# A change to a kernel

A Trainium2 kernel in raw Bass. Each change is traced through the code before it is run; then its result is given, and at the end why.

## The inputs

The reference program's inputs, by name, type and shape:

~~~text
x: float32 [64, 32, 512]
cond_128: float32 [64, 128]
fside_S_0: float32 [32]
L0_cond_W0: float32 [128, 128]
L0_cond_b0: float32 [128]
L0_cond_W1: float32 [128, 128]
L0_cond_b1: float32 [128]
L0_cond_W2: float32 [128, 8]
L0_cond_b2: float32 [8]
L0_cond_weight: float32 [8, 32, 32, 1]
L0_cond_bias_k: float32 [8, 32]
L0_attn_in_proj_w: float32 [10304, 512]
L0_attn_conv_weight: float32 [6144, 4]
L0_attn_conv_bias: float32 [6144]
L0_attn_dt_bias: float32 [64]
L0_attn_A_log: float32 [64]
L0_attn_D: float32 [64]
L0_attn_norm_weight: float32 [4096]
L0_attn_out_proj_w: float32 [512, 4096]
L0_cond2_weight: float32 [32, 8, 9]
L0_cond2_c_weight: float32 [32, 128]
L0_ffn_weight: float32 [512, 512]
L0_ffn_bias: float32 [512]
L0_ffn_centroids: float32 [64, 512]
L0_ffn_assignments: int32 [512]
~~~

## The kernel

This version passes the check below. Parts that the changes do not touch are left out, as marked.

~~~python
from contextlib import ExitStack
import concourse.bass as bass
from concourse import mybir
from concourse.alu_op_type import AluOpType as ALU
F32 = mybir.dt.float32
FR = mybir.dt.float32r
I32 = mybir.dt.int32
ACT = mybir.ActivationFunctionType
AX = mybir.AxisListType
NT = 16
NS = 32
RW = 3
# ... lines 13 to 19 stand in the diff
PP, PT, PG, PY, PO = (0, 1, 2), 6, 3, (4, 5), (7, 7, 5, 4)
SEG = (7, 4)
TB = ((PO[2], PT), (PT, PO[0]))
FB = ((SEG[0], PY[0]), (SEG[0], PY[1]))
BLOCK_AT = {0: 1, 15: 2, 16: 3}
TURNED = {0: 0, 1: 1, 16: 2, 17: 3}
class Signal:
    def __init__(self, sem, events=(0,), step=1):
        self.sem = sem
        self.value = {event: step * (n + 1) for n, event in enumerate(events)}
# ... lines 30 to 33 left out
    def wait_ge(self, signal, event=0):
        value = signal.value[event]
        if self.passed.get(signal, 0) < value:
            self.engine.wait_ge(signal.sem, value)
            self.passed[signal] = value
def bc(a, *shape):
    return a.to_broadcast(list(shape))
def f(a):
    return a.bitcast(F32)
def who(n):
    return n // 16, (n % 16) // 2, n % 2
# ... lines 45 to 48 left out
def before(n, i, back=2):
    return divmod(4 * n + i - back, 4)
# ... lines 51 to 57 stand in the diff
            return ctx.enter_context(nc.sbuf_tensor(name, shape, dt))
        def signal(name, events=(0,), step=1):
            return Signal(ctx.enter_context(nc.semaphore("s_" + name)), events, step)
        acc = sb("acc", [128, NT, 512])
        xh = sb("xh", [128, 4, 1024], FR)
        xl = sb("xl", [128, 4, 1024], FR)
        wh = sb("wh", [128, 10, 512], FR)
        wl = sb("wl", [128, 10, 512], FR)
        oh = sb("oh", [128, 4, 512], FR)
# ... lines 67 to 75 stand in the diff
        dr = sb("dr", [128, 256])
        dtt = sb("dtt", [128, 8, 64])
        rw = sb("rw", [128, RW, 512])
        ro = sb("ro", [128, RO, 512])
        pb = sb("pb", [128, 576])
        xb = sb("xb", [128, 160], FR)
        cb = sb("cb", [128, 2, 512])
        big = sb("big", [128, 9216])
# ... lines 84 to 90 stand in the diff
        ysum = sb("ysum", [128, 256])
        vr = sb("vr", [128, 4])
        rs = sb("rs", [128, 4])
        mh = sb("mh", [128, 2])
        C = sb("C", [128, C_END])
        P = sb("P", [128, P_END])
        AW = sb("AW", [128, NT, 32])
        bd2 = sb("bd", [128, 3, 128])
        ab2 = sb("ab", [128, 3, 128], FR)
        sm = sb("sm", [64, 64])
        scol = sb("scol", [128, 1])
        w4 = sb("w4", [128, 3, 32])
        cxb = sb("cxb", [128, 4, NT])
# ... lines 104 to 111 stand in the diff
        Mb = big[:, 6144:7168].rearrange("p (b h q t) -> p b h q t", b=2, h=8, q=2)
        Bs = big[:, 8192:8704]
# ... lines 114 to 120 stand in the diff
        W0, W1, eT, W2 = gin_t[:, 0:128], gin_t[:, 128:256], gin_t[:, 256:320], gin_t[:, 320:328]
        h1, h2 = yg[:, 0:64], yg[:, 64:128]
# ... lines 123 to 163 left out
        turns = [(n, m) for n in range(NS) for m in range(10)]
        conved = [(n, m) for n in range(NS) for m in range(6)]
        groups = [(n, g[-1]) for n in range(NS) for g in sums(n)]
        blocks = range(4)
# ... lines 168 to 174 left out
        ld_bf, ld_as = signal("ld_bf", step=16), signal("ld_as", step=16)
# ... lines 176 to 182 stand in the diff
        mix_pool = signal("mxp", [(c, k) for c in range(1, 4) for k in (8, 4, 2, 1)])
        mix_prod, mix_w = signal("mxt", range(2)), signal("awt", range(2))
        cx_pe, cx_ok, w4_ok = signal("cx"), signal("cxm", range(3)), signal("w4")
        wd_hi, wd_lo, rate_in, rate = signal("wd"), signal("wdl"), signal("al", range(2)), signal("rate")
        bd_ok, ab_ok = signal("bd", range(NT)), signal("ab", range(NT))
        X_ok, x_hi, x_lo = signal("X", range(NT)), signal("xh", range(NT)), signal("xl", range(NT))
# ... lines 189 to 195 stand in the diff
        o_lo = signal("o_lo", [(u, j) for u in range(16) for j in range(4)])
# ... lines 197 to 204 stand in the diff
        y_ok, yg_ok, yq_ok = signal("y", tiles), signal("yg", tiles), signal("yq", tiles)
        y_hi, y_lo, ys1, ys2 = signal("yh", tiles), signal("yl", tiles), signal("ys1", tiles), signal("ys2", tiles)
        S_ok, var_ok, rs_ok = signal("S", groups), signal("var", groups), signal("rs", groups)
        O_ok, acc_ok = signal("O", tiles), signal("acc", tiles)
# ... lines 209 to 216 left out
        top, top_neg, f_exp, f_rec = signal("fm", range(NT)), signal("fn", range(NT)), signal("se", range(NT)), signal("frc", range(NT))
# ... lines 218 to 223 left out
        def sync_program(e):
            sp = Once(e)
            e.dma_start(gin_t, gin).then_inc(ld_g.sem, 16)
            e.dma_start(P[:, :], prm).then_inc(ld_p.sem, 16)
            e.dma_start(C[:, :], cst).then_inc(ld_c.sem, 16)
# ... lines 229 to 237 left out
            e.dma_start(Lt[:, 512:1024], ctxw).then_inc(ld_cx.sem, 16)
            for c in range(1, 4):
                e.dma_start(acc[:, 4 * c:4 * c + 4, :], x[4 * c:4 * c + 4].rearrange("t p d -> p t d")).then_inc(ld_x[c].sem, 16)
            def load_w(u, m):
                q = 10 * u + m
                sp.wait_ge(w_lo, divmod(q - RW, 10))
                sp.wait_ge(w_hi, divmod(q - RW, 10))
                e.dma_start(rw[:, q % RW, :], w_in[10 * (u % 8) + m]).then_inc(ld_w[q % RW].sem, 16)
            def load_o(u, j):
                q = 4 * u + j
                if q >= RO:
# ... lines 249 to 254 stand in the diff
            def load_G(T):
                sp.wait_ge(x2_out[T // 4], 4 * (T // 4) + 3)
                if T < 8:
                    sp.wait_ge(proj_ok, (END, 3))
                else:
                    sp.wait_ge(conv_ok, T // 4 - 2)
                src = bass.AP(x2s.tensor, T * 128 * 512, [[128, 128], [32 * 512, 4], [1, 128]])
                e.dma_start(G_quad(T // 4)[:, T % 4], src).then_inc(ld_G[T // 4].sem, 16)
            def store(T, done):
                sp.wait_ge(done, T)
                e.dma_start(out[T], acc[:, T, :]).then_inc(stored.sem, 16)
            for m in range(RW, 10):
                load_w(0, m)
# ... lines 268 to 276 stand in the diff
            sp.wait_ge(w_lo, (15, 9))
            for k in (0, 1):
                e.dma_start(raws[k], w_ffn[k]).then_inc(ld_f[k].sem, 16)
            sp.wait_ge(o_lo, (15, 3))
            e.dma_start(raws[2], w_ffn[2]).then_inc(ld_f[2].sem, 16)
            for T in range(8):
                load_G(T)
            sp.wait_ge(silu_ok, (END, 5))
            e.dma_start(raws[3], w_ffn[3]).then_inc(ld_f[3].sem, 16)
            e.dma_start(bB, b_ffn).then_inc(ld_bf.sem, 16)
            sp.wait_ge(M_ok, (END, 3))
            e.dma_start(asi, asg).then_inc(ld_as.sem, 16)
# ... lines 289 to 298 left out
            sp.wait_ge(stored, order_out[-1])
        def tensor_program(e):
            pe = Once(e)
            def keep_busy(times):
                pe.wait_ge(ones)
                for _ in range(times):
# ... lines 305 to 311 stand in the diff
                if T == 0:
# ... lines 313 to 317 left out
                else:
                    pe.wait_ge(x_lo, {5: 1, 6: 2, 7: 4}.get(T, T - 1))
                if n >= 1:
                    pe.wait_ge(dtx_ok, (n - 1, 3))
                e.matmul(PS[:, bank, :].rearrange("p (k t) -> p k t", k=4), onr,
                         bc(ab2[:, T % 3, :].rearrange("p (k t) -> p k t", k=1), 128, 4, 128), start=True, stop=False)
                for k in range(4):
                    mm = e.matmul(PS[:, bank, 128 * k:128 * k + 128], acc[:, T, 128 * k:128 * k + 128], bd,
                                  start=False, stop=(k == 3))
                mm.then_inc(X_ok.sem, 1)
            def dt_product(b):
                a = 512 * (b % 2)
                pe.wait_ge(wd_hi)
                pe.wait_ge(wd_lo)
                pe.wait_ge(x_lo, 4 * b + 3)
                if b == 0:
                    pe.wait_ge(x_lo, 0)
                else:
                    pe.wait_ge(dtx_ok, ({1: 0, 2: 15, 3: 16}[b], 1))
                i = 0
                for k in range(4):
                    for w, v in ((wdh, xh), (wdh, xl), (wdl, xh)):
                        mm = e.matmul(PS[0:64, PT, :], w[:, 64 * k:64 * k + 64], v[:, k, a:a + 512], start=(i == 0), stop=(i == 11))
# ... lines 341 to 353 stand in the diff
                u, q, a = n // 2, 10 * n + m, 512 * (n % 2)
                pe.wait_ge(w_hi, (u, m))
                pe.wait_ge(w_lo, (u, m))
                pe.wait_ge(x_lo, 4 * (2 * half + tb) + 3)
# ... lines 358 to 363 left out
                elif q == 2:
                    pe.wait_ge(x_lo, 3)
                i = 0
                for k in range(4):
                    for w, v in ((wh, xh), (wh, xl), (wl, xh)):
                        mm = e.matmul(PS[:, proj_bank(n, m), :], w[:, m, 128 * k:128 * k + 128], v[:, k, a:a + 512],
# ... lines 370 to 391 stand in the diff
                    if n == 0:
                        pe.wait_ge(d_max, (0, 1))
                        pe.wait_ge(x_lo, 7)
                    else:
                        pe.wait_ge(dtx_ok, (n - 1, 3))
                        pe.wait_ge(acc_ok, (n - 1, 2))
                    if n in BLOCK_AT and n >= 1:
# ... lines 399 to 405 stand in the diff
                    a = 128 * (2 * r + i)
                    for j in range(4):
                        for v in (0, 1):
                            p, c = slice(64 * v, 64 * v + 64), 256 * i + 64 * j
                            mm = e.transpose(PS[:, TB[r][v], c:c + 64], xs[p, j, a:a + 128], ident[p, 64 * v:64 * v + 64])
                mm.then_inc(T_ok.sem, 1)
            def G_all(n):
# ... lines 413 to 417 left out
                for i in range(4):
                    for q in range(4):
                        a = 128 * i + 32 * q
                        mm = e.matmul(PS[32 * q:32 * q + 32, PG, 32 * i:32 * i + 32], Bs[:, a:a + 32], Cs[:, a:a + 32],
                                      start=True, stop=True)
                mm.then_inc(G_ok.sem, 1)
            def Y(n, i):
                r = i % 2
                pe.wait_ge(M_ok, (n, i))
                pe.wait_ge(dtx_ok, (n, i))
# ... lines 428 to 434 stand in the diff
                    else:
                        pe.wait_ge(x_lo, 7)
                for h in range(8):
                    for q in range(2):
                        c, p, a = 64 * (h % 2), slice(64 * q, 64 * q + 64), 256 * r + 64 * (h // 2)
                        mm = e.matmul(PS[c:c + 64, PY[q], a:a + 64], dtx[p, r, 64 * h:64 * h + 64], Mb[p, r, h], start=True, stop=True)
                mm.then_inc(Y_ok.sem, 1)
            def S(n, group):
# ... lines 443 to 452 left out
                else:
                    pe.wait_ge(var_ok, (n, group[0] - 1))
                    if n == END:
                        pe.wait_ge(acc_ok, (n, 0))
                for i in group:
                    mm = e.matmul(PS[:, S_bank(n, i), 256 + i:257 + i], yss[:, i, :], C[:, C_ONE:C_ONE + 1], start=True, stop=True)
                mm.then_inc(S_ok.sem, 1)
            def O(n, i):
# ... lines 461 to 473 left out
                for j in range(4):
                    for v, w in ((yh, oh), (yh, ol), (yl, oh)):
                        mm = e.matmul(PS[:, O_bank(n, i), :], v[:, r, 128 * j:128 * j + 128], w[:, j, :], start=(q == 0), stop=(q == 11))
                        q += 1
                mm.then_inc(O_ok.sem, 1)
            def context():
                pe.wait_ge(ld_cx)
                pe.wait_ge(G_masked, 0)
                for g in range(4):
                    mm = e.matmul(PS[:, PG, 256 + 64 * g:320 + 64 * g], Lt[:, 512 + 128 * g:640 + 128 * g], eT, start=True, stop=True)
                mm.then_inc(cx_pe.sem, 1)
            def stage(n):
                b = BLOCK_AT.get(n)
                for m in range(10):
# ... lines 488 to 501 left out
                    if n and m in (1, 3, 4, 5):
                        i = (1, 3, 4, 5).index(m)
                        O(n - 1, i)
                        if i != 1:
# ... lines 506 to 515 stand in the diff
                        Y(n, 1)
            def conv2(c):
# ... lines 518 to 525 left out
                for a in (1, 0, 2):
                    lo, hi = (1, 128) if a == 0 else (0, 128) if a == 1 else (0, 127)
                    for k in range(4):
                        for b in range(4):
                            g = (b + k) % 4
                            p = slice(32 * g, 32 * g + 32)
                            mm = e.matmul(PS[32 * b:32 * b + 32, g, :].rearrange("p (t j) -> p t j", t=4)[:, :, lo:hi], w4[p, a, :],
                                          G_quad(c)[p, :, b, lo + a - 1:hi + a - 1], start=(a == 1), stop=(a == 2))
                mm.then_inc(conv_ok.sem, 1)
            def turn(T):
# ... lines 536 to 541 left out
                for g in range(4):
                    mm = e.transpose(turned[:, g], xs[:, T % 4, 128 * g:128 * g + 128], ident)
                mm.then_inc(x3t.sem, 1)
            def ffn(T, c):
# ... lines 546 to 560 left out
                for k in range(4):
                    for v, w in ((True, fh), (True, fl), (False, fh)):
                        mm = e.matmul(PS[:, ffn_bank(T, c), 0:288], x3_slot(v, T)[:, 128 * k:128 * k + 128],
# ... lines 564 to 614 left out
            e.matmul(PS[:, PT, :], csel, ohf, start=True, stop=True).then_inc(rsel2_ok.sem, 1)
            for T in range(LATE + 1, NT):
                ffn(T, 0)
        def scalar_program(e):
            act = Once(e)
            def split_w_hi(u, m):
# ... lines 621 to 624 left out
                e.copy(wh[:, m, :], rw[:, q % RW, :]).then_inc(w_hi.sem, 1)
            def split_o_hi(u, j):
                q, c = 4 * u + j, P_NW + 4 * (u % 8) + j
                act.wait_ge(ld_o[q % RO], (u, j))
                if u >= 1:
                    act.wait_ge(O_ok, (2 * u - 1, 3))
                e.mul(oh[:, j, :], ro[:, q % RO, :], P[:, c:c + 1]).then_inc(o_hi.sem, 1)
            def mixed_hi(T):
                a = 128 * (T % 8)
                act.wait_ge(X_ok, T)
                e.copy(xh[:, :, a:a + 128], PS[:, X_bank(T), :].rearrange("p (k t) -> p k t", k=4)).then_inc(x_hi.sem, 1)
            def dt_first(b):
                bias = P[0:64, P_DTB:P_DTB + 1]
# ... lines 638 to 643 stand in the diff
                    e.activation(da[64 * r:64 * r + 64, :], PS[0:64, PT, 256 * r:256 * r + 256], ACT.Abs, bias=bias).then_inc(d_abs.sem, 1)
                for r in range(2):
                    e.activation(pb[64 * r:64 * r + 64, 0:256], PS[0:64, PT, 256 * r:256 * r + 256], ACT.Relu,
                                 bias=bias).then_inc(d_max.sem, 1)
                act.wait_ge(d_abs, (b, 1))
# ... lines 649 to 658 stand in the diff
                if m < 6:
# ... lines 660 to 676 left out
            def silu(n, m):
                act.wait_ge(tap, (n, m, 2))
                if m < 2:
                    if n >= 1:
                        act.wait_ge(G_ok, n - 1)
                    dst = (Bs, Cs)[m]
                else:
# ... lines 684 to 688 left out
                    dst = xs[:, m - 2, :]
                e.activation(dst, cb[:, (6 * n + m) % 2, :], ACT.Silu).then_inc(silu_ok.sem, 1)
            def scale_x(n, j):
                half, g, tb = who(n)
# ... lines 693 to 695 left out
                    act.wait_ge(y_ok, (n - 1, 3))
# ... lines 697 to 708 stand in the diff
                    act.wait_ge(cx_ok, 2)
                else:
                    act.wait_ge(ys1, before(n, i, 1))
# ... lines 712 to 718 stand in the diff
            def stage(n):
                b = BLOCK_AT.get(n)
                for m in range(10):
# ... lines 722 to 730 left out
                    if b is not None and m == 9:
# ... lines 732 to 735 left out
                    if m == 6 and n in TURNED:
                        dt_turned(TURNED[n])
                    if n == 0 and m < 6:
                        split_w_hi(0, m + 4)
                    if 1 <= m <= 6 and m != 2:
# ... lines 741 to 748 stand in the diff
                    if m in (7, 8):
# ... lines 750 to 754 left out
                    if b is not None and 2 <= m <= 5:
# ... lines 756 to 766 left out
            def x3_high(T):
                act.wait_ge(x3t, T)
                if T >= LATE:
                    act.wait_ge(O_ok, (END, 3))
# ... lines 771 to 823 left out
        def vector_program(e):
# ... lines 825 to 847 left out
            def mixed_lo(T):
                a = 128 * (T % 8)
                src = PS[:, X_bank(T), :].rearrange("p (k t) -> p k t", k=4)
# ... lines 851 to 863 left out
            def dt_series(b, first, last):
                d, x_ = dt_max, dt_x
                for k in range(first, last):
# ... lines 867 to 869 left out
                    else:
# ... lines 871 to 874 left out
                        dve.wait_ge(d_step, (b, k - 1))
# ... lines 876 to 881 left out
                        elif k == 4:
                            op = e.tensor_scalar(dr[:, :], x_, ATANH[4], None, ALU.mult)
                        elif k < 8:
                            op = e.scalar_tensor_tensor(out=dr[:, :], in0=dr[:, :], scalar=ATANH[8 - k], in1=x_, op0=ALU.add, op1=ALU.mult)
                        elif k == 8:
                            op = e.scalar_tensor_tensor(out=x_, in0=dr[:, :], scalar=ATANH[0], in1=x_, op0=ALU.add, op1=ALU.mult)
                        elif k == 9:
                            op = e.scalar_tensor_tensor(out=dr[:, :], in0=x_, scalar=1.0, in1=da[:, :], op0=ALU.add, op1=ALU.mult)
                        elif k == 10:
                            op = e.scalar_tensor_tensor(out=dr[:, :], in0=dr[:, :], scalar=2.0, in1=d, op0=ALU.mult, op1=ALU.add)
                        else:
# ... lines 893 to 904 stand in the diff
                e.scalar_tensor_tensor(out=ol[:, j, :], in0=ro[:, q % RO, :], scalar=P[:, c:c + 1], in1=f(oh[:, j, :]),
                                       op0=ALU.mult, op1=ALU.subtract).then_inc(o_lo.sem, 1)
            def taps(n, m):
                half, g, tb = who(n)
# ... lines 909 to 912 left out
                for i, d in enumerate((1, 2, 3)):
                    if i:
                        dve.wait_ge(tap, (n, m, i - 1))
                    e.scalar_tensor_tensor(out=cv[:, :, d:32], in0=pv[:, :, 0:32 - d],
                                           scalar=P[:, P_CW + 4 * c + 3 - d:P_CW + 4 * c + 4 - d],
                                           in1=cv[:, :, d:32], op0=ALU.mult, op1=ALU.add).then_inc(tap.sem, 1)
            def G_mask(n):
                dve.wait_ge(G_ok, n)
                if n >= 1:
                    dve.wait_ge(M_ok, (n - 1, 3))
                e.tensor_tensor(gmt[:, :, :].rearrange("p i (q t) -> p i q t", q=2),
                                bc(PS[:, PG, 0:128].rearrange("p (i o t) -> p i o t", i=4, o=1), 128, 4, 2, 32),
                                bc(C[:, C_GM:C_GM + 64].rearrange("p (o q t) -> p o q t", o=1, q=2), 128, 4, 2, 32),
                                ALU.mult).then_inc(G_masked.sem, 1)
            def scale_turned(n, i):
                half, g, tb = who(n)
                r, b0 = i % 2, TB[i // 2][0]
                dve.wait_ge(T_ok, (n, i | 1))
                dve.wait_ge(dt_ok, 2 * half + tb)
                if (n, i) >= (0, 2):
                    dve.wait_ge(Y_ok, before(n, i))
                e.tensor_tensor(dtx[:, r, :].rearrange("p (j v c) -> p j v c", j=4, v=2),
                                PS[:, b0:b0 + 2, 256 * r:256 * r + 256].rearrange("p v (j c) -> p j v c", j=4),
                                bc(dtt[:, 4 * tb + i, 8 * g:8 * g + 8].rearrange("p (j v o) -> p j v o", j=4, v=2), 128, 4, 2, 64),
                                ALU.mult).then_inc(dtx_ok.sem, 1)
# ... lines 938 to 944 stand in the diff
            def y_out(n, i):
# ... lines 946 to 962 left out
                e.tensor_tensor(ygb[r].rearrange("p (j t) -> p j t", j=4), y[:, r, :].rearrange("p (j t) -> p j t", j=4),
                                gate[:, :, a:a + 128], ALU.mult).then_inc(yg_ok.sem, 1)
# ... lines 965 to 970 left out
            def add_out(n, i):
                half, g, tb = who(n)
# ... lines 973 to 980 left out
            def stage(n):
                b = BLOCK_AT.get(n)
                series = {0: (0, {1: (0, 2), 2: (2, 4), 3: (4, 7), 4: (7, 9), 5: (9, 12)})}.get(n)
                for m in range(10):
# ... lines 985 to 1013 left out
                    elif m == 3:
# ... lines 1015 to 1024 stand in the diff
                        dt_series(0, *((0, 2), (2, 4), (4, 7), (7, 9), (9, 12))[m - 1])
                    if b is not None and m == 9:
# ... lines 1027 to 1034 stand in the diff
                        split_o_lo(n // 2, m - 6)
                    if b is not None and 2 <= m <= 5:
                        mixed_lo(4 * b + m - 2)
            def x3_low(T):
                dve.wait_ge(x3_hi, T)
                e.tensor_tensor(x3_slot(False, T), PS[:, PT, :], f(x3_slot(True, T)), ALU.subtract).then_inc(x3_lo.sem, 1)
# ... lines 1041 to 1049 left out
            def ffn_rows(T):
# ... lines 1051 to 1076 left out
                if T < APART:
                    e.tensor_scalar(d, d, qs[:, T:T + 1], None, ALU.mult).then_inc(res_ok.sem, 1)
                else:
                    e.scalar_tensor_tensor(out=d, in0=d, scalar=qs[:, T:T + 1], in1=acc[:, T, :],
                                           op0=ALU.mult, op1=ALU.add).then_inc(res_ok.sem, 1)
            def choose(T):
                d = spots[T]
                if T >= LATE:
                    dve.wait_ge(ff_ok, (T, 0))
                    dve.wait_ge(late_sum, T)
                    e.scalar_tensor_tensor(out=d[:, 0:288], in0=PS[:, ffn_bank(T, 0), 0:288], scalar=qs[:, T:T + 1],
                                           in1=d[:, 0:288], op0=ALU.mult, op1=ALU.add).then_inc(dense_ok.sem, 1)
# ... lines 1089 to 1095 left out
            e.memset(mh[:, :], -0.5).then_inc(half_neg.sem, 1)
            e.memset(Lt[:, 0:512], 1.0).then_inc(fill.sem, 1)
# ... lines 1098 to 1105 stand in the diff
            dve.wait_ge(soft, 0)
            e.tensor_reduce(nm1, lg, AX.X, ALU.max, negate=True).then_inc(soft.sem, 1)
# ... lines 1108 to 1110 left out
            e.tensor_scalar(att, eb, rc1, None, ALU.mult).then_inc(soft.sem, 1)
            dve.wait_ge(soft, 3)
            e.tensor_tensor(attx, bc(att.rearrange("p (o k) -> p o k", o=1), 64, 16, 8),
                            bc(C[0:64, C_T16:C_T16 + 16].rearrange("p (t o) -> p t o", o=1), 64, 16, 8), ALU.mult).then_inc(soft.sem, 1)
# ... lines 1115 to 1117 left out
            e.tensor_copy(attT.rearrange("p (u b) -> p u b", u=2),
                          bc(PS[0:8, PY[1], 0:64].rearrange("p (u b) -> p u b", u=1), 8, 2, 64)).then_inc(mix_out.sem, 1)
# ... lines 1120 to 1125 left out
            e.tensor_tensor(agb[64:128, :], PS[64:128, PG, 64:96], f(agb[64:128, :]), ALU.subtract).then_inc(mix_out.sem, 1)
# ... lines 1127 to 1174 left out
            e.tensor_scalar(csel, bc(sm[:, 40:41], 64, 128), 0.01, None, ALU.is_gt).then_inc(cols_ok.sem, 1)
# ... lines 1176 to 1178 left out
        def gpsimd_program(e):
            pool = Once(e)
            def mixing_weights(c):
# ... lines 1182 to 1184 left out
                e.tensor_tensor(tmp, bc(attr[:, 4 * c:4 * c + 4, :].rearrange("p t (o k) -> p t o k", o=1), 128, 4, 32, 8),
                                bc(wb.rearrange("p (u o) k -> p u o k", u=1), 128, 4, 32, 8), ALU.mult).then_inc(mix_pool.sem, 1)
                for k in (4, 2, 1):
                    dst = tmp[:, :, :, 0:k] if k > 1 else AW[:, 4 * c:4 * c + 4, :].rearrange("p t (o k) -> p t o k", k=1)
                    pool.wait_ge(mix_pool, (c, 2 * k))
                    e.tensor_tensor(dst, tmp[:, :, :, 0:k], tmp[:, :, :, k:2 * k], ALU.add).then_inc(mix_pool.sem, 1)
            def split_w_lo(u, m):
# ... lines 1192 to 1210 stand in the diff
                    pool.wait_ge(ys2, before(n, i, 1))
# ... lines 1212 to 1216 left out
            def y_low(n, i):
                r = i % 2
                pool.wait_ge(y_hi, (n, i))
                e.tensor_tensor(yl[:, r, :], ygb[r], f(yh[:, r, :]), ALU.subtract).then_inc(y_lo.sem, 1)
            def rstd(n, group):
# ... lines 1222 to 1224 left out
                if n >= 1:
                    pool.wait_ge(acc_ok, (n - 1, group[-1]))
                e.tensor_tensor(rs[:, a:b], vr[:, a:b], bc(mh[:, 0:1], 128, b - a), ALU.pow).then_inc(rs_ok.sem, 1)
            def stage(n):
                for m in range(10):
                    if n:
# ... lines 1231 to 1235 left out
                        if m == 3:
# ... lines 1237 to 1244 stand in the diff
                        y_low(n - 1, 3)
# ... lines 1246 to 1249 left out
            def late_base(T):
                d, row = spots[T], qs[:, T:T + 1]
                pool.wait_ge(q_ok, T)
                e.tensor_tensor(d[:, 0:288], bB[:, 0:288], bc(row, 128, 288), ALU.mult).then_inc(late_bias.sem, 1)
                pool.wait_ge(dense_ok, (T, 1))
                e.tensor_tensor(d[:, 288:512], d[:, 288:512], bc(row, 128, 224), ALU.mult).then_inc(late_dense.sem, 1)
                pool.wait_ge(late_bias, T)
                pool.wait_ge(late_dense, T)
                pool.wait_ge(acc_ok, last_acc(T))
                e.tensor_tensor(d, d, acc[:, T, :], ALU.add).then_inc(late_sum.sem, 1)
            def finish_apart(T):
# ... lines 1261 to 1264 left out
                e.tensor_tensor(d, d, rows, ALU.mult).then_inc(apart_sel.sem, 1)
# ... lines 1266 to 1296 left out
def kernel(x, cond_128, fside_S_0, L0_cond_W0, L0_cond_b0, L0_cond_W1, L0_cond_b1, L0_cond_W2, L0_cond_b2,
# ... lines 1298 to 1303 left out
    A = np.asarray
# ... lines 1305 to 1324 left out
    cwp = np.stack([cw[c:c + 128] for c in cc], axis=1).reshape(128, 192)
    cbp = np.stack([cb[c:c + 128] for c in cc], axis=1)
    Dp = np.repeat(A(L0_attn_D), 64).reshape(32, 128).T
    nw = A(L0_attn_norm_weight).reshape(32, 128).T
    dtb = np.tile(A(L0_attn_dt_bias), 2)[:, None]
    alog = np.tile(A(L0_attn_A_log), 2)[:, None]
    prm = cat([cwp, cbp, Dp, nw, A(L0_cond_b0)[:, None], A(L0_cond_b1)[:, None], dtb, alog, np.tile(A(fside_S_0).reshape(4, 8).T, (16, 1))], axis=1)
    p = np.arange(128)
    s = p % 32
    seq = p // 32
# ... lines 1335 to 1341 stand in the diff
    tap = 4 * (q // 32)[None, :] + (p % 4)[:, None] - (q % 32 // 8)[None, :]
    cst[:, C_WM:C_WM + 96] = (tap >= 0) & (tap <= 8)
# ... lines 1344 to 1350 stand in the diff
    cst[:, C_E2:C_E2 + 64] = p[:, None] % 64 == b[None, :]
    w2 = A(L0_cond2_weight)
    cw4 = w2[(8 * seq[:, None] + (q % 8)[None, :]), (s // 4)[:, None], np.clip(tap, 0, 8)]
    ctxw = cat([np.tile(A(L0_cond2_c_weight)[8 * g:8 * g + 8].T, (1, 16)) for g in range(4)], axis=1)
    w_ffn = cat([A(L0_ffn_weight)[by_phase].T, A(L0_ffn_centroids).T], axis=1)[by_phase].reshape(4, 128, 576)
    b_ffn = np.tile(cat([A(L0_ffn_bias)[by_phase], np.zeros(64, np.float32)])[None, :], (128, 1))
    asg = np.tile(A(L0_ffn_assignments)[by_phase][None, :], (64, 1))
    arrays = dict(x=xa, emb=embT, gin=gin, b2=b2, wbank=wbank, biask=A(L0_cond_bias_k), w_in=w_in, w_dt=w_dt, w_out=w_out,
                  prm=prm, cst=cst, cw4=cw4, ctxw=ctxw, w_ffn=w_ffn, b_ffn=b_ffn, asg=asg)
    nc = bacc.Bacc("TRN2", target_bir_lowering=False, num_devices=1, dynamic_dma_scratch_size=1024)
    maps, args = {}, []
    for name, a in arrays.items():
        a = np.ascontiguousarray(a)
        maps[f"in_{name}"] = a
# ... lines 1365 to 1370 stand in the diff
~~~

## The check

Each version is built for the chip and then run in the instruction-level simulator with its race detector on. The run must end, and the outputs must be finite and agree with the reference within bounds. A version can fail by a data race, a semaphore race, a deadlock, NaN or inf, wrong values, a read of memory that it has not written, or a refusal by the build. The simulator fills memory that was never written with NaN and refuses most reads of bytes that still belong to an earlier tile.

## Change 1, to the kernel above

~~~diff
--- before.py
+++ after.py
@@ -13,7 +13,7 @@
 RO = 2
 LATE, APART = 10, 4
 END = NS - 1
-C_ID, C_U, C_GM, C_WM, C_ONE, C_R, C_V, C_B4, C_T16, C_IOTA, C_E2, C_END = 0, 128, 256, 384, 512, 640, 768, 800, 804, 820, 821, 885
+C_ID, C_GM, C_WM, C_ONE, C_R, C_EQ, C_B4, C_T16, C_IOTA, C_E2, C_END = 0, 128, 192, 288, 416, 544, 576, 580, 596, 597, 661
 P_CW, P_CB, P_D, P_NW, P_B0, P_B1, P_DTB, P_AL, P_FS, P_END = 0, 192, 240, 272, 304, 305, 306, 307, 308, 312
 ATANH = (0.3333333366025886, 0.19999853166420317, 0.14296178984803795, 0.10853288028800023, 0.11612164156967222)
 GELU_IN = 128 + 128 + 64 + 8
@@ -51,7 +51,7 @@
 def last_acc(T):
     return 16 * (T // 8) + 14 + (T // 4) % 2, T % 4
 def adaln_attn_ffn_kernel(nc, x, emb, gin, b2, wbank, biask, w_in, w_dt, w_out, prm, cst, cw4, ctxw,
-                          w_ffn, b_ffn, asg, x2s, out):
+                          w_ffn, b_ffn, asg, x2s, rates, out):
     ctx = ExitStack()
     with ctx:
         def sb(name, shape, dt=F32):
@@ -67,9 +67,8 @@
         ol = sb("ol", [128, 4, 512], FR)
         yh = sb("yh", [128, 2, 512], FR)
         yl = sb("yl", [128, 2, 512], FR)
-        uf = sb("uf", [128, 128], FR)
-        ah = sb("ah", [128, 8, 64], FR)
-        al = sb("al", [128, 8, 64], FR)
+        dab = sb("dab", [128, 1024])
+        diag = sb("diag", [128, 1024])
         wdh = sb("wdh", [128, 256], FR)
         wdl = sb("wdl", [128, 256], FR)
         da = sb("da", [128, 256])
@@ -84,7 +83,6 @@
         dtx = sb("dtx", [128, 2, 512])
         Lt = sb("Lt", [128, 1024])
         gmt = sb("gmt", [128, 4, 64])
-        csel = sb("csel", [64, 128])[:, :]
         y = sb("y", [128, 2, 512])
         yq = sb("yq", [128, 512])
         yg = sb("yg", [128, 512])
@@ -104,8 +102,6 @@
         s4 = sb("s4", [128, 8])
         qs = sb("qs", [128, NT])
         PS = ctx.enter_context(nc.psum_tensor("PS", [128, 8, 512], F32))
-        avh = yh[:, :, :].rearrange("p b t -> p (b t)")
-        avl = yl[:, :, :].rearrange("p b t -> p (b t)")
         xs = big[:, 0:2048].rearrange("p (j t) -> p j t", j=4)
         gate = big[:, 2048:4096].rearrange("p (j t) -> p j t", j=4)
         xsd = big[:, 4096:6144].rearrange("p (j t) -> p j t", j=4)
@@ -114,7 +110,7 @@
         Cs = big[:, 8704:9216]
         ygb = (yg[:, :], big[:, 7680:8192])
         yss = big[:, 7168:7680].rearrange("p (i t) -> p i t", i=4)
-        pmx = gmt[:, 2, :]
+        pmx, csel = gmt[:, 2, :], dab[0:64, 0:128]
         ident = C[:, C_ID:C_ID + 128]
         onr, agb = xb[:, 0:128], xb[:, 128:160]
         gin_t = y[:, 0, 0:GELU_IN]
@@ -176,7 +172,7 @@
         ld_G = [signal(f"ld_G{c}", range(4 * c, 4 * c + 4), 16) for c in range(4)]
         x2_out = [signal(f"x2_out{c}", range(4 * c, 4 * c + 4), 16) for c in range(4)]
         half_neg, fill, ones, table = signal("mh"), signal("fill"), signal("ones"), signal("table")
-        uf_ok = signal("uf", range(2))
+        onr_ok, diag_ok = signal("onr"), signal("diag")
         mlp, mlp_act = signal("mlp", range(3)), signal("mlpa", range(2))
         soft, soft_exp = signal("sx", range(5)), signal("sxe")
         mix, mix_out = signal("mix", range(3)), signal("mx", range(4))
@@ -189,7 +185,9 @@
         D_ok, d_abs, d_max = signal("D", blocks), *(signal(k, [(b, r) for b in blocks for r in range(2)]) for k in ("dv", "dre"))
         d_exp, d_step = signal("de", blocks), signal("dch", [(b, k) for b in blocks for k in range(11)])
         d_done, DT_ok = signal("dsp", blocks), signal("DT", blocks)
-        dt_ok, a_hi, a_lo = signal("dtt", blocks), signal("ah", blocks), signal("alo", blocks)
+        dt_ok, rate_exp, rate_zero = signal("dtt", blocks), signal("rx", blocks), signal("rz", blocks)
+        rate_out = [signal(f"ro{b}", range(16), 16) for b in blocks]
+        ld_rate = signal("ld_rate", range(NS), 64)
         w_hi = signal("w_hi", [(u, m) for u in range(16) for m in range(10)])
         w_lo = signal("w_lo", [(u, m) for u in range(16) for m in range(10)])
         o_hi = signal("o_hi", [(u, j) for u in range(16) for j in range(4)])
@@ -197,8 +195,7 @@
         proj_ok, evac_ok = signal("proj", turns), signal("ev", turns)
         tap, silu_ok = signal("tap", [(n, m, i) for n, m in conved for i in range(3)]), signal("silu", conved)
         xsd_ok = signal("xsd", tiles)
-        av_hi, av_lo = signal("avh", range(NS)), signal("avl", range(NS))
-        seg_ok, L_ok = signal("seg", [(n, r) for n in range(NS) for r in range(2)]), signal("L", [(n, r) for n in range(NS) for r in range(2)])
+        L_ok = signal("L", range(NS))
         T_ok = signal("T", [(n, i) for n in range(NS) for i in (1, 3)])
         G_ok, G_masked = signal("G", range(NS)), signal("Gm", range(NS))
         dtx_ok, M_ok, Y_ok = signal("dtx", tiles), signal("M", tiles), signal("Y", tiles)
@@ -249,6 +246,23 @@
                     sp.wait_ge(o_lo, divmod(q - RO, 4))
                     sp.wait_ge(o_hi, divmod(q - RO, 4))
                 e.dma_start(ro[:, q % RO, :], w_out[4 * (u % 8) + j]).then_inc(ld_o[q % RO].sem, 16)
+            def store_rate(b):
+                sp.wait_ge(rate_zero, b)
+                for r in range(2):
+                    for i in range(2):
+                        for q in range(4):
+                            dst = bass.AP(rates.tensor, b * 32768 + 1024 * q + 256 * (2 * r + i), [[4096, 8], [32, 8], [1, 32]])
+                            a = 128 * i + 32 * q
+                            e.dma_start(dst, da[64 * r:64 * r + 64, a:a + 32]).then_inc(rate_out[b].sem, 16)
+            def load_rate(n):
+                half, g, tb = who(n)
+                b = 2 * half + tb
+                sp.wait_ge(rate_out[b], 15)
+                if n >= 1:
+                    sp.wait_ge(L_ok, n - 1)
+                for q in range(4):
+                    src = bass.AP(rates.tensor, b * 32768 + g * 4096 + 1024 * q, [[0, 32], [1, 1024]])
+                    e.dma_start(dab[32 * q:32 * q + 32, :], src).then_inc(ld_rate.sem, 16)
             def store_x2(T):
                 sp.wait_ge(acc_ok, last_acc(T))
                 e.dma_start(x2s[T], acc[:, T, :]).then_inc(x2_out[T // 4].sem, 16)
@@ -268,9 +282,19 @@
             for u in range(16):
                 for j in range(4):
                     load_o(u, j)
+                    if u % 8 == 0 and j == 2:
+                        store_rate(u // 4)
+                        load_rate(2 * u)
+                if u % 8:
+                    load_rate(2 * u + 1)
                 if u < 15:
                     for m in range(10):
                         load_w(u + 1, m)
+                if u % 8 == 0:
+                    store_rate(u // 4 + 1)
+                    load_rate(2 * u + 1)
+                if u % 8 != 7:
+                    load_rate(2 * u + 2)
                 if u == 8:
                     for T in range(8):
                         store_x2(T)
@@ -305,7 +329,7 @@
                     e.matmul(PS[:, PP[0], :], yh[:, 0, 0:128], yh[:, 0, :], start=True, stop=True)
             def mix_tile(T, n):
                 bd, bank = bd2[:, T % 3, :], X_bank(T)
-                pe.wait_ge(uf_ok, 0)
+                pe.wait_ge(onr_ok)
                 pe.wait_ge(bd_ok, T)
                 pe.wait_ge(ab_ok, T)
                 pe.wait_ge(ld_x0[T] if T < 4 else ld_x[T // 4])
@@ -341,13 +365,13 @@
                         i += 1
                 mm.then_inc(D_ok.sem, 1)
             def dt_turn(b, n):
-                pe.wait_ge(d_done, b)
+                pe.wait_ge(d_step, (b, 10))
                 if n:
                     pe.wait_ge(acc_ok, (n - 1, 1))
                 else:
                     pe.wait_ge(x_lo, 5)
-                for i, src in enumerate((dr[:, 0:128], dr[:, 128:256], da[:, 0:128], da[:, 128:256])):
-                    mm = e.transpose(PS[:, SEG[0], 128 * i:128 * i + 128], src, ident)
+                for i in range(2):
+                    mm = e.transpose(PS[:, SEG[0], 128 * i:128 * i + 128], dr[:, 128 * i:128 * i + 128], ident)
                 mm.then_inc(DT_ok.sem, 1)
             def proj(n, m):
                 half, g, tb = who(n)
@@ -370,22 +394,6 @@
                                       start=(i == 0), stop=(i == 11))
                         i += 1
                 mm.then_inc(proj_ok.sem, 1)
-            def decay_sums(n):
-                pe.wait_ge(av_hi, n)
-                pe.wait_ge(av_lo, n)
-                pe.wait_ge(uf_ok, 1)
-                if n == 0:
-                    pe.wait_ge(a_lo, 0)
-                for r in range(2):
-                    if r == 0 and n - 1 in BLOCK_AT:
-                        pe.wait_ge(a_hi, BLOCK_AT[n - 1])
-                        pe.wait_ge(a_lo, BLOCK_AT[n - 1])
-                    if n >= 1:
-                        pe.wait_ge(acc_ok, (n - 1, 1 + 2 * r))
-                    else:
-                        pe.wait_ge(x_lo, 5 + 2 * r)
-                    e.matmul(PS[:, SEG[r], :], uf[:, :], avh[:, 512 * r:512 * r + 512], start=True, stop=False)
-                    e.matmul(PS[:, SEG[r], :], uf[:, :], avl[:, 512 * r:512 * r + 512], start=False, stop=True).then_inc(seg_ok.sem, 1)
             def turn_x(n, r):
                 if r == 0:
                     pe.wait_ge(silu_ok, (n, 5))
@@ -399,7 +407,8 @@
                         pe.wait_ge(x_lo, 4 * BLOCK_AT[n] + 3)
                 else:
                     pe.wait_ge(dtx_ok, (n, 1))
-                    pe.wait_ge(L_ok, (n, 0))
+                    if n in TURNED:
+                        pe.wait_ge(dt_ok, TURNED[n])
                     if n in BLOCK_AT:
                         pe.wait_ge(d_max, (BLOCK_AT[n], 1))
                 for i in (0, 1):
@@ -428,7 +437,6 @@
                 if i == 2:
                     pe.wait_ge(y_ok, (n, 1))
                 if i == 0:
-                    pe.wait_ge(L_ok, (n, 1))
                     pe.wait_ge(dtx_ok, (n, 1))
                     if n >= 1:
                         pe.wait_ge(acc_ok, (n - 1, 3))
@@ -506,10 +514,8 @@
                             S(n - 1, {0: (0,), 2: (1, 2), 3: (3,)}[i])
                     if m == 7:
                         turn_x(n, 0)
-                    if m == 8:
-                        decay_sums(n)
-                        if b is not None:
-                            dt_product(b)
+                    if m == 8 and b is not None:
+                        dt_product(b)
                     if m == 9:
                         turn_x(n, 1)
                         Y(n, 0)
@@ -638,6 +644,7 @@
                 act.wait_ge(D_ok, b)
                 if b >= 1:
                     act.wait_ge(DT_ok, b - 1)
+                    act.wait_ge(rate_out[b - 1], 15)
                 else:
                     act.wait_ge(mix, 2)
                 for r in range(2):
@@ -649,10 +656,11 @@
                 e.activation(dt_x, da[:, :], ACT.Exp, scale=-1.0).then_inc(d_exp.sem, 1)
             def dt_turned(b):
                 a = 4 * (b % 2)
-                dt, av = (PS[:, SEG[0], k:k + 256].rearrange("p (i r c) -> p i r c", i=2, r=2) for k in (0, 256))
+                act.wait_ge(d_done, b)
+                e.activation(da[:, :], da[:, :], ACT.Exp).then_inc(rate_exp.sem, 1)
                 act.wait_ge(DT_ok, b)
-                e.copy(dtt[:, a:a + 4, :].rearrange("p (r i) c -> p i r c", r=2), dt).then_inc(dt_ok.sem, 1)
-                e.copy(ah[:, a:a + 4, :].rearrange("p (r i) c -> p i r c", r=2), av).then_inc(a_hi.sem, 1)
+                e.copy(dtt[:, a:a + 4, :].rearrange("p (r i) c -> p i r c", r=2),
+                       PS[:, SEG[0], 0:256].rearrange("p (i r c) -> p i r c", i=2, r=2)).then_inc(dt_ok.sem, 1)
             def evac(n, m):
                 half, g, tb = who(n)
                 act.wait_ge(proj_ok, (n, m))
@@ -697,12 +705,6 @@
                 else:
                     act.wait_ge(mix_pool, (3, 1))
                 e.mul(xsd[:, j, :], xs[:, j, :], P[:, c:c + 1]).then_inc(xsd_ok.sem, 1)
-            def expo(n):
-                for r in range(2):
-                    act.wait_ge(seg_ok, (n, r))
-                    if n >= 1:
-                        act.wait_ge(M_ok, (n - 1, 3))
-                    e.activation(Lt[:, 512 * r:512 * r + 512], PS[:, SEG[r], :], ACT.Exp).then_inc(L_ok.sem, 1)
             def y_square(n, i):
                 act.wait_ge(y_ok, (n, i))
                 if (n, i) == (0, 0):
@@ -712,7 +714,6 @@
                 e.activation(yq[:, :], y[:, i % 2, :], ACT.Square).then_inc(yq_ok.sem, 1)
             def y_high(n, i):
                 act.wait_ge(yg_ok, (n, i))
-                act.wait_ge(seg_ok, (n, 1))
                 if (n, i) >= (0, 2):
                     act.wait_ge(O_ok, before(n, i))
                 e.copy(yh[:, i % 2, :], ygb[i % 2]).then_inc(y_hi.sem, 1)
@@ -741,8 +742,6 @@
                         silu(n, m - 1)
                     if n and m == 3:
                         y_high(n - 1, 3)
-                    if m == 8:
-                        expo(n)
                     if m == 6:
                         scale_x(n, 0)
                         scale_x(n, 1)
@@ -893,12 +892,11 @@
                             e.tensor_scalar(da[:, :], dr[:, :], scol[:, :], -120.0, ALU.mult, ALU.max).then_inc(d_done.sem, 1)
                             continue
                     op.then_inc(d_step.sem, 1)
-            def dt_turned(b):
-                a = 4 * (b % 2)
-                dve.wait_ge(a_hi, b)
-                e.tensor_tensor(al[:, a:a + 4, :].rearrange("p (r i) c -> p i r c", r=2),
-                                PS[:, SEG[0], 256:512].rearrange("p (i r c) -> p i r c", i=2, r=2),
-                                f(ah[:, a:a + 4, :].rearrange("p (r i) c -> p i r c", r=2)), ALU.subtract).then_inc(a_lo.sem, 1)
+            def decays(n):
+                dve.wait_ge(ld_rate, n)
+                if n == 0:
+                    dve.wait_ge(diag_ok)
+                e.tensor_tensor_scan(Lt[:, :], dab[:, :], diag[:, :], 0.0, ALU.mult, ALU.max).then_inc(L_ok.sem, 1)
             def split_o_lo(u, j):
                 q, c = 4 * u + j, P_NW + 4 * (u % 8) + j
                 dve.wait_ge(o_hi, (u, j))
@@ -938,7 +936,7 @@
             def decayed(n, i):
                 if (n, i) >= (0, 2):
                     dve.wait_ge(Y_ok, before(n, i))
-                dve.wait_ge(L_ok, (n, i // 2))
+                dve.wait_ge(L_ok, n)
                 dve.wait_ge(G_masked, n)
                 e.tensor_tensor(Mb[:, i % 2], bc(Lt[:, 256 * i:256 * i + 256].rearrange("p (h o t) -> p h o t", h=8, o=1), 128, 8, 2, 32),
                                 bc(gmt[:, i, :].rearrange("p (o q t) -> p o q t", o=1, q=2), 128, 8, 2, 32), ALU.mult).then_inc(M_ok.sem, 1)
@@ -1015,10 +1013,14 @@
                         G_mask(n)
                     if n == 0 and m == 6:
                         side_inputs()
+                        e.tensor_copy(diag[:, :].rearrange("p (a t) -> p a t", a=32),
+                                      bc(C[:, C_EQ:C_EQ + 32].rearrange("p (a t) -> p a t", a=1), 128, 32, 32)).then_inc(diag_ok.sem, 1)
+                    if m == (9 if n in TURNED else 7):
+                        decays(n)
                     if m == 8:
                         scale_turned(n, 0)
                         scale_turned(n, 1)
-                    if m == 9:
+                    if m == (9 if n in TURNED else 8):
                         decayed(n, 0)
                         decayed(n, 1)
                     if n == 0 and 1 <= m <= 5:
@@ -1027,8 +1029,6 @@
                         dt_series(b, 0, 2)
                     if n - 1 in BLOCK_AT and m in (4, 5):
                         dt_series(BLOCK_AT[n - 1], *((2, 7), (7, 12))[m - 4])
-                    if m == 6 and n in TURNED:
-                        dt_turned(TURNED[n])
                     if m < 6:
                         taps(n, m)
                     if n % 2 == 0 and m >= 6:
@@ -1098,8 +1098,7 @@
             dve.wait_ge(fill)
             e.tensor_copy(yh[:, 0, :], Lt[:, 0:512]).then_inc(ones.sem, 1)
             dve.wait_ge(ld_c)
-            e.tensor_copy(onr, C[:, C_ONE:C_ONE + 128]).then_inc(uf_ok.sem, 1)
-            e.tensor_copy(uf[:, :], C[:, C_U:C_U + 128]).then_inc(uf_ok.sem, 1)
+            e.tensor_copy(onr, C[:, C_ONE:C_ONE + 128]).then_inc(onr_ok.sem, 1)
             dve.wait_ge(mlp, 2)
             dve.wait_ge(ld_b2)
             e.tensor_tensor(lg, PS[0:64, PT, 0:8], b2t, ALU.add).then_inc(soft.sem, 1)
@@ -1192,19 +1191,9 @@
                 q = 10 * u + m
                 pool.wait_ge(w_hi, (u, m))
                 e.tensor_tensor(wl[:, m, :], rw[:, q % RW, :], f(wh[:, m, :]), ALU.subtract).then_inc(w_lo.sem, 1)
-            def decays(n):
-                half, g, tb = who(n)
-                b = 2 * half + tb
-                pool.wait_ge(dt_ok, b)
-                pool.wait_ge(a_hi, b)
-                pool.wait_ge(a_lo, b)
-                if n >= 1:
-                    pool.wait_ge(O_ok, (n - 1, 3))
-                for src, dst, done in ((ah, avh, av_hi), (al, avl, av_lo)):
-                    e.tensor_tensor(dst.rearrange("p (i h t) -> p i h t", i=4, h=8),
-                                    bc(f(src[:, 4 * tb:4 * tb + 4, 8 * g:8 * g + 8]).rearrange("p i (h o) -> p i h o", o=1), 128, 4, 8, 32),
-                                    bc(C[:, C_V:C_V + 32].rearrange("p (a b t) -> p a b t", a=1, b=1), 128, 4, 8, 32),
-                                    ALU.mult).then_inc(done.sem, 1)
+            def first_rates(b):
+                pool.wait_ge(rate_exp, b)
+                e.memset(da[:, :].rearrange("p (a t) -> p a t", t=32)[:, :, 0], 0.0).then_inc(rate_zero.sem, 1)
             def y_sum(n, i):
                 pool.wait_ge(yq_ok, (n, i))
                 if (n, i) >= (0, 1):
@@ -1237,8 +1226,8 @@
                             y_sum(n - 1, 2)
                             y_low(n - 1, 2)
                             y_sum(n - 1, 3)
-                    if m == 6:
-                        decays(n)
+                    if m == 6 and n in TURNED:
+                        first_rates(TURNED[n])
                     if n == 0 and m < 6:
                         split_w_lo(0, m + 4)
                     if n and m == 3:
@@ -1335,7 +1324,6 @@
     same = seq[:, None] == seq[None, :]
     cst = np.zeros((128, C_END), np.float32)
     cst[:, C_ID:C_ID + 128] = np.eye(128)
-    cst[:, C_U:C_U + 128] = same & (p[:, None] > p[None, :])
     t = np.arange(64)
     cst[:, C_GM:C_GM + 64] = (t[None, :] // 32 == seq[:, None] % 2) & (t[None, :] % 32 >= s[:, None])
     q = np.arange(96)
@@ -1344,7 +1332,7 @@
     cst[:, C_ONE:C_ONE + 128] = 1.0
     b = np.arange(64)
     cst[:64, C_R:C_R + 128] = (b[:, None] % 4) == seq[None, :]
-    cst[:, C_V:C_V + 32] = s[:, None] <= np.arange(32)[None, :]
+    cst[:, C_EQ:C_EQ + 32] = s[:, None] == np.arange(32)[None, :]
     cst[:, C_B4:C_B4 + 4] = seq[:, None] == np.arange(4)[None, :]
     cst[:64, C_T16:C_T16 + 16] = (b[:, None] // 4) == np.arange(16)[None, :]
     cst[:, C_IOTA] = p
@@ -1365,6 +1353,7 @@
         args.append(nc.dram_tensor(f"in_{name}", a.shape, mybir.dt.from_np(a.dtype), kind="ExternalInput").ap())
     o = nc.dram_tensor("out_x", (16, 128, 512), F32, kind="ExternalOutput").ap()
     x2s = nc.dram_tensor("x2s", (16, 128, 512), F32, kind="Internal").ap()
-    adaln_attn_ffn_kernel(nc, *args, x2s, o)
+    rates = nc.dram_tensor("rates", (4, 8, 4, 1024), F32, kind="Internal").ap()
+    adaln_attn_ffn_kernel(nc, *args, x2s, rates, o)
     r = run_bass_kernel_spmd(nc, [maps], core_ids=[0])
     return r.results[0]["out_x"].reshape(64, 32, 4, 128).transpose(0, 1, 3, 2).reshape(64, 32, 512)
~~~

### Trace

1. Hunks, in order.
 - C_* offsets repacked: C_U and C_V go, C_EQ comes, C_END 885 to 661.
 - A `rates` argument (DRAM).
 - uf, ah, al dropped; dab, diag [128,1024] added; the csel tile becomes `dab[0:64, 0:128]`; avh/avl aliases of yh/yl removed.
 - Signals: uf_ok, a_hi, a_lo, av_*, seg_ok go; onr_ok, diag_ok, rate_exp, rate_zero, rate_out[4], ld_rate come; L_ok is one event per n.
 - SP: store_rate, load_rate and their places.
 - PE: mix_tile wait; dt_turn with two transposes; decay_sums removed; waits in turn_x and Y.
 - ACT: dt_first waits rate_out; dt_turned does Exp on da; expo removed; y_high loses its seg_ok wait.
 - DVE: dt_turned becomes decays (a scan); the diag fill; decayed at m=8 or 9.
 - Pool: decays becomes first_rates.
 - Host: cst columns and the DRAM tensor.

2. Space. All tiles are printed. acc, xh, xl, wh, wl, oh, ol, yh, yl give 131072; dab and diag 8192 (139264); wdh, wdl, da, dr, dtt 6144 (145408); rw, ro, pb, xb, cb 17280 (162688); big, dtx, Lt, gmt 46080 (208768); y, yq, yg, ysum 9216 (217984); vr, rs, mh 40; C 2644; P, AW, bd2, ab2 6368; sm, scol, w4, cxb, s4, qs 996. The sum is 228032. The SBUF page of the Trainium skill gives 224 KiB, 229376; less 1024 of scratch is 228352. It leaves 320 bytes. Padding vr, rs, mh, scol and C to 32 bytes costs 96. It fits, narrowly.

3. Constants. GM 128..192 (64 used), WM 192..288 (96 used), ONE 288..416, R 416..544, EQ 544..576, B4, T16, IOTA, E2 597..661. No overlap with the printed widths.

4. Arithmetic of the scan. `e.tensor_tensor_scan(Lt[:, :], dab[:, :], diag[:, :], 0.0, ALU.mult, ALU.max)` gives state = max(rate_t * state, [t == s]). For t < s the state is 0, at t = s it is 1, then it multiplies exp(a) for s < u <= t. The old matmul summed a over s < u <= t, then Exp. For t < s the old value was 1, but `C_GM` masks it. Does state leak from one head to the next? first_rates zeroes column 0 of every 32, so at t=0 the product is 0. The clamp at -120 gives Exp near 0, finite. It agrees.

5. Layout. da partition is 64r + head, column 128i + 32q + t. The store goes to b*32768 + 1024q + 256(2r+i) with head split [[4096,8],[32,8]], so group g is at 4096g and h at 32h. load_rate reads g*4096 + 1024q, 1024 long, into partitions 32q..32q+31 by a zero step. decayed reads `Lt[:, 256*i:...]` as (h, t): the same order. The largest store index is 98304+28672+3072+768+255 = 131071, the last element. Is a [64,32] source against an [8,8,32] destination accepted? The counts are both 2048 and each side is linear; the printed lines do not decide the builder's view. A small risk remains.

6. Counts. rate_out[b]: 16 DMAs of 16, and event 15 is 256, the full sum. ld_rate: four DMAs make 64 per n. The DMA page of the Trainium skill warns that transfers sharing a semaphore can fill a partial count; load_rate(n) waits `L_ok, n - 1`, and that scan waited 64n, so only one group is in flight and only its full count is awaited. This is sound. DRAM read after write is ordered by `sp.wait_ge(rate_out[b], 15)`.

7. SP order, hang question. u=0: load_o(0,2) needs o_lo(0,0), made by DVE at stage 0, m=6; store_rate(0) needs rate_zero 0 from Pool m=6, after ACT's Exp; load_rate(0) follows. DVE takes decays(0) at m=9, after split_o_lo(0,2), whose load is already issued. load_o(0,3) follows on SP and does not wait for L_ok. At the end of u=0, load_w(1,9) needs split (1,6), which needs PE to reach proj(1,6), not decays(1); the ACT/Pool places of that split are left out. Then store_rate(1), load_rate(1), and load_rate(2) after L_ok 1. u=1: load_rate(3) after o_lo(1,1) (stage 2, m=7) and L_ok 2; load_rate(4) after load_w(2,9). u=7: load_rate(15), no 16. u=8: store_rate(2), load_rate(16), later 17 and 18. u=15 ends with 31. Every n occurs once, in order, ahead of its decays.

8. da reuse. dt_first(1) at stage 0, m=9, waits rate_out[0] 256, whose stores need no later DVE work. dt_first(3) at stage 16 waits rate_out[2] likewise. The chain d_done, Exp, rate_exp, memset, rate_zero, DMA, rate_out covers every writer and reader of da.

9. Banks. TB is ((5,6),(6,7)), so turn_x(n,1) writes bank 7, which ACT's dtt copy reads after dt_turn. The new wait `dt_ok, TURNED[n]` closes that. add_out of (n-1,0..1) on bank 7 is covered by `acc_ok, (n - 1, 2)` in turn_x(n,0); n=0 has x_lo 7. Bank 4 loses its Exp reader; Y(n,0) keeps acc_ok(n-1,3). dt_turn now waits d_step (b,10), the last write of dr; k=11 only reads dr. dt_product still waits dtx_ok.

10. Lt and removed waits. Does decays(n) overwrite Lt under readers? decayed(n-1,3) is on the same engine, and G_mask(n), earlier in stage n, waits M_ok(n-1,3). For n=0 PE's context() reads Lt[512:1024]; DVE calls side_inputs just before, at m=6, but its waits are left out. Since cx_ok comes from the context product, DVE presumably waits cx_pe there; the printed lines show no breach. y_high losing seg_ok goes with avh; `O_ok, before(n, i)` protects yh, and yl through y_hi. Pool's O_ok wait served avh/avl only.

11. csel in dab: DVE writes it after decays(31), which waited for the last load, and no later load exists. diag is filled before decays(0), with a wait on diag_ok. The scan's two SBUF inputs both start at partition 0, so the Vector page's quadrant rule in the Trainium skill is met.

12. Forecast. No printed line leaves an access open. The riskiest new access is DMA's refill of dab against the scan, closed by `sp.wait_ge(L_ok, n - 1)`. Residual doubt lies in the tight space, the unequal DMA shapes and the hidden wait for context(). The version should pass.

Verdict before the run: it passes the check (chance of passing: 75 in 100).

### Result

The version passed the check. It also gave the right result on a Trainium2 chip.

## Why change 1 passed

A near version was refused by the build:

~~~text
AssertionError: ran out of SBUF while allocating tensor AW (dt.float32[128, 16, 32]); need 2048B, have 1600B (base=227744, top=229344)
  line 1358, in kernel: adaln_attn_ffn_kernel(nc, *args, x2s, rates, o)
  line 96, in adaln_attn_ffn_kernel: AW = sb("AW", [128, NT, 32])
  line 58, in sb: return ctx.enter_context(nc.sbuf_tensor(name, shape, dt))
~~~

From that version to this one (the hunks that bear on the fault; 3 others are left out):

~~~diff
--- before.py
+++ after.py
@@ -68,5 +68,5 @@
         yh = sb("yh", [128, 2, 512], FR)
         yl = sb("yl", [128, 2, 512], FR)
-        dab = sb("dab", [128, 2, 1024])
+        dab = sb("dab", [128, 1024])
         diag = sb("diag", [128, 1024])
         wdh = sb("wdh", [128, 256], FR)
@@ -84,5 +84,4 @@
         Lt = sb("Lt", [128, 1024])
         gmt = sb("gmt", [128, 4, 64])
-        csel = sb("csel", [64, 128])[:, :]
         y = sb("y", [128, 2, 512])
         yq = sb("yq", [128, 512])
@@ -112,5 +111,5 @@
         ygb = (yg[:, :], big[:, 7680:8192])
         yss = big[:, 7168:7680].rearrange("p (i t) -> p i t", i=4)
-        pmx = gmt[:, 2, :]
+        pmx, csel = gmt[:, 2, :], dab[0:64, 0:128]
         ident = C[:, C_ID:C_ID + 128]
         onr, agb = xb[:, 0:128], xb[:, 128:160]
@@ -260,9 +259,9 @@
                 b = 2 * half + tb
                 sp.wait_ge(rate_out[b], 15)
-                if n >= 2:
-                    sp.wait_ge(L_ok, n - 2)
+                if n >= 1:
+                    sp.wait_ge(L_ok, n - 1)
                 for q in range(4):
                     src = bass.AP(rates.tensor, b * 32768 + g * 4096 + 1024 * q, [[0, 32], [1, 1024]])
-                    e.dma_start(dab[32 * q:32 * q + 32, n % 2, :], src).then_inc(ld_rate[n % 2].sem, 16)
+                    e.dma_start(dab[32 * q:32 * q + 32, :], src).then_inc(ld_rate.sem, 16)
             def store_x2(T):
                 sp.wait_ge(acc_ok, last_acc(T))
~~~

The easiest place to break was SBUF space. The near version stopped at `AW`, needing 2048 B with 1600 B left (`base=227744, top=229344`). It had `dab = sb("dab", [128, 2, 1024])`, 8192 B per partition, and a separate `csel`, 512 B. This version's `dab = sb("dab", [128, 1024])` frees 4096 B, and `csel` taken as `dab[0:64, 0:128]` frees 512 B.

The base before `AW` therefore falls to 223136, leaving 6208. `AW`, `bd2`, `ab2`, `sm`, `scol`, `w4`, `cxb`, `s4` and `qs` need 6116 B, or 6144 if `scol` is padded to 32 B, as the SBUF padding rule suggests. About 64 B remain. The limit comes from the message, the sizes from the code.

A single `dab` then needs protection against refill under the scan. `load_rate` supplies it with `sp.wait_ge(L_ok, n - 1)`, while the scan waits for the full `ld_rate` count. `csel` is written after the scan of n = 31, which `decayed` has waited for on the same engine with `dve.wait_ge(L_ok, n)`, and with no later load. The near message tests only the space; what would happen without the `L_ok` wait was not run.

The trace in hindsight. The forecast was right. Step 2 decided it, and step 6 closed the refill. Step 2 is false in "It leaves 320 bytes" and in its limit 228352: its tile sum 228032 is right, but the message's top and base leave about 64 B, because the base carries about 1152 B beyond the listed tiles padded to 32 B. The verdict survives. Step 10's "presumably waits cx_pe" rested on left-out lines, as did step 7's places of the split and step 8's place of `dt_first`. The result settles the doubts on space, unequal DMA shapes and the `context()` reader for the build, the simulator run and the chip run given.

To carry over. When a change adds large SBUF tiles to a nearly full kernel, add the tiles up and leave room for what the allocator takes besides them; when a double buffer is cut to one, check that the refill waits for the last reader.
